# A change to a kernel

A Trainium2 kernel in Tile for eight cores. Each change is traced through the code before it is run; then its result is given, and at the end why.

## The reference

~~~python
import numpy as np
import jax
import jax.numpy as jnp
def _softmax(x, axis=-1):
    return jax.nn.softmax(x, axis=axis)
def _gelu(x):
    return jax.nn.gelu(x, approximate=True)
def _silu(x):
    return jax.nn.silu(x)
def _sigmoid(x):
    return jax.nn.sigmoid(x)
def _layernorm(x, axis=-1, eps=1e-5):
    m = jnp.mean(x, axis=axis, keepdims=True)
    v = jnp.var(x, axis=axis, keepdims=True)
    return (x - m) / jnp.sqrt(v + eps)
def _scatter_add(tgt, idx, src, axis=0):
    return tgt.at[idx].add(src)
def _segment_sum(src, seg, n):
    return jax.ops.segment_sum(src, seg, n)
kernel_name = 'mk_adj_preln_d1_adj_512_981dc4'
def setup_float32(seed: int = 0):
    np.random.seed(seed)
    _w = jnp.asarray
    def _rec_inputs():
        import jax
        import jax.numpy as jnp
        _gk = jax.random.key(0)
        x = 7.22e-05 + 1 * jax.random.normal(jax.random.fold_in(_gk, 1), (16, 1024, 512), jnp.float32)
        _a = jax.random.bernoulli(jax.random.fold_in(_gk, 2), 0.00390625, (16, 1024, 1024))
        _a = jnp.logical_or(_a, jnp.swapaxes(_a, -1, -2))
        _a = jnp.logical_or(_a, jnp.eye(1024, dtype=bool))
        _af = _a.astype(jnp.float32)
        _af = _af * jax.random.uniform(jax.random.fold_in(_gk, 3), (16, 1024, 1024), jnp.float32, 0.05, 1)
        adj = _af
        return x, adj
    x, adj = _rec_inputs()
    def _L0_gnn_setup():
        import jax, jax.numpy as jnp
        import numpy as np
        B, N, D = (8, 2048, 512)
        key = jax.random.key(0)
        ks = jax.random.split(key, 8)
        scale = 0.5 / np.sqrt(D)
        x = jax.random.normal(ks[0], (B, N, D), dtype=jnp.float32)
        adj = jax.random.uniform(ks[1], (B, N, N), dtype=jnp.float32)
        Wq_w = jax.random.normal(ks[2], (D, D), dtype=jnp.float32) * scale
        Wk_w = jax.random.normal(ks[3], (D, D), dtype=jnp.float32) * scale
        Wv_w = jax.random.normal(ks[4], (D, D), dtype=jnp.float32) * scale
        Wq_b = jnp.zeros((D,), dtype=jnp.float32)
        Wk_b = jnp.zeros((D,), dtype=jnp.float32)
        Wv_b = jnp.zeros((D,), dtype=jnp.float32)
        return {'x': x, 'adj': adj, 'Wq_w': Wq_w, 'Wq_b': Wq_b, 'Wk_w': Wk_w, 'Wk_b': Wk_b, 'Wv_w': Wv_w, 'Wv_b': Wv_b}
    _L0_gnn_all = _L0_gnn_setup()
    _L0_gnn_in = {k: v for k, v in _L0_gnn_all.items() if k in ('Wq_w', 'Wq_b', 'Wk_w', 'Wk_b', 'Wv_w', 'Wv_b', )}
    del _L0_gnn_all
    return {
        "x": x,
        "adj": adj,
        "L0_gnn_Wq_w": _L0_gnn_in["Wq_w"],
        "L0_gnn_Wq_b": _L0_gnn_in["Wq_b"],
        "L0_gnn_Wk_w": _L0_gnn_in["Wk_w"],
        "L0_gnn_Wk_b": _L0_gnn_in["Wk_b"],
        "L0_gnn_Wv_w": _L0_gnn_in["Wv_w"],
        "L0_gnn_Wv_b": _L0_gnn_in["Wv_b"],
    }
def reference_float32(x, adj, L0_gnn_Wq_w, L0_gnn_Wq_b, L0_gnn_Wk_w, L0_gnn_Wk_b, L0_gnn_Wv_w, L0_gnn_Wv_b):
    import jax
    import jax.numpy as jnp
    def _L0_gnn_ref(x, adj, Wq_w, Wq_b, Wk_w, Wk_b, Wv_w, Wv_b):
        import jax, jax.numpy as jnp
        import numpy as np
        B, N, D = (8, 2048, 512)
        query = jnp.einsum('bnd,od->bno', x, Wq_w) + Wq_b
        keyt = jnp.einsum('bnd,od->bno', x, Wk_w) + Wk_b
        value = jnp.einsum('bnd,od->bno', x, Wv_w) + Wv_b
        weight = jnp.einsum('bqd,bkd->bqk', query, keyt)
        weight = adj * jnp.exp(weight)
        weight = weight / jnp.sum(weight, axis=2, keepdims=True)
        return jnp.einsum('bqk,bkd->bqd', weight, value)
    h = jnp.maximum(_layernorm(x, axis=-1), 0.0)
    x = x + _L0_gnn_ref(h, adj, L0_gnn_Wq_w, L0_gnn_Wq_b, L0_gnn_Wk_w, L0_gnn_Wk_b, L0_gnn_Wv_w, L0_gnn_Wv_b)
    return x
_drawn_inputs = setup_float32
def setup_float32(seed=0):
    import zlib
    import numpy as np
    out = dict(_drawn_inputs(seed))
    spreads = {'L0_gnn_Wq_b': (0.0, 0.1), 'L0_gnn_Wk_b': (0.0, 0.1), 'L0_gnn_Wv_b': (0.0, 0.1)}
    factors = {}
    for name, (base, spread) in spreads.items():
        noise = np.random.default_rng([zlib.crc32(name.encode()), seed]).standard_normal(out[name].shape)
        drawn = base * np.exp(spread * noise) if base else spread * noise
        out[name] = jnp.asarray(drawn.astype(out[name].dtype))
    for name, factor in factors.items():
        out[name] = (out[name] * factor).astype(out[name].dtype)
    return out
def setup_inputs():
    return {k: jnp.asarray(v).astype(jnp.bfloat16) for k, v in setup_float32(0).items()}
def reference(**inputs):
    out = reference_float32(**{k: v.astype(jnp.float32) for k, v in inputs.items()})
    return jax.tree.map(lambda v: v.astype(jnp.bfloat16), out)
~~~

## The kernel

This version passes the check below.

~~~python
from concourse import mybir, bass
from concourse.libnrt import ArmIdentity
from concourse.kernels.custom_comms.operand import get_peer_info
from concourse.masks import make_identity
BF = mybir.dt.bfloat16
F32 = mybir.dt.float32
ALU = mybir.AluOpType
AF = mybir.ActivationFunctionType
ET = mybir.EngineType
N, D, EPS = 1024, 512, 1e-5
P = "L0_gnn_"
ALL = [list(range(8))]
def input_shard_spec():
    s = ("core_a", "core_b", "hbm")
    return {"x": (s, None, None), "adj": (s, None, None)}
def kernel(tc, ins, outs):
    nc = tc.nc
    x, adj, out = ins["x"], ins["adj"], outs[0]
    ov = out.rearrange("(r b) (t p) d -> r b t p d", r=8, p=128)
    pa = {}
    for k in range(128):
        a = ArmIdentity(k, n=128)
        pa[a.logical] = a.pa
    with (
        tc.tile_pool(name="const", bufs=1) as const,
        tc.tile_pool(name="recvp", bufs=1) as recvp,
        tc.tile_pool(name="work", bufs=2) as work,
        tc.tile_pool(name="small", bufs=4) as small,
        tc.tile_pool(name="psmm", bufs=4, space=bass.MemoryType.PSUM) as psmm,
        tc.tile_pool(name="psu", bufs=2, space=bass.MemoryType.PSUM) as psu,
        tc.tile_pool(name="psr", bufs=2, space=bass.MemoryType.PSUM) as psr,
    ):
        hrT = const.tile([128, 4, 4, 2, 4, 32], BF, name="hrT")
        warm = hrT[:].rearrange("p e c u a s -> p (e c u a s)")[:, 0:512]
        nc.vector.memset(warm, 0.0)
        ident = const.tile([128, 128], BF, name="ident")
        make_identity(nc, ident[:])
        ones = const.tile([128, 1], BF, name="ones")
        nc.vector.memset(ones[:], 1.0)
        epst = const.tile([128, 1], F32, name="epst")
        nc.vector.memset(epst[:], EPS)
        mhalf = const.tile([128, 8], F32, name="mhalf")
        nc.vector.memset(mhalf[:], -0.5)
        wq = const.tile([128, 4, D], BF, name="wq")
        wk = const.tile([128, 4, D], BF, name="wk")
        wv = const.tile([128, 4, D], BF, name="wv")
        bq = const.tile([128, 4], BF, name="bq")
        bv = const.tile([128, D], BF, name="bv")
        x0p = [const.tile([128, 2, D], BF, name=f"x0p{g}") for g in range(4)]
        x1 = const.tile([128, 8, D], BF, name="x1")
        a4 = [[const.tile([128, 16, 256], BF, name=f"a4_{b}_{h}") for h in range(2)] for b in range(2)]
        recv = [recvp.tile([128, 7, D], BF, name=f"recv{k}") for k in range(8)]
        PAIRS = ((0, 1), (2, 3), (4, 5), (6, 7))
        def xt(b, t):
            if b == 1:
                return x1[:, t, :]
            g = next(g for g in range(4) if t in PAIRS[g])
            return x0p[g][:, PAIRS[g].index(t), :]
        xv = x.rearrange("b (t p) d -> b p t d", p=128)
        def load_x0(g):
            t = PAIRS[g][0]
            nc.sync.dma_start(x0p[g][:], xv[0, :, t:t + 2, :])
        def load_a(b, h):
            for q in range(4):
                src = adj[b, h * 512:(h + 1) * 512, q * 256:(q + 1) * 256].rearrange("(p r) c -> r p c", r=32)
                nc.sync.dma_start(a4[b][h][q * 32:(q + 1) * 32], src)
        wqv = ins[P + "Wq_w"].rearrange("(c p) d -> p c d", p=128)
        wkv = ins[P + "Wk_w"].rearrange("(c p) d -> p c d", p=128)
        wvv = ins[P + "Wv_w"].rearrange("(c p) d -> p c d", p=128)
        load_x0(0)
        for c in range(4):
            if c == 1:
                load_x0(1)
            nc.sync.dma_start(wq[:, c, :], wqv[:, c, :])
            nc.sync.dma_start(wk[:, c, :], wkv[:, c, :])
        nc.sync.dma_start(bq[:], ins[P + "Wq_b"].rearrange("(c p) -> p c", p=128))
        load_x0(2)
        load_x0(3)
        nc.sync.dma_start(wv[:], wvv)
        load_a(0, 0)
        nc.sync.dma_start(bv[:], ins[P + "Wv_b"][None, :].to_broadcast([128, D]))
        nc.sync.dma_start(x1[:], xv[1])
        load_a(0, 1)
        load_a(1, 0)
        load_a(1, 1)
        m = const.tile([128, 4, D], BF, name="m")
        wvt = const.tile([128, 4, D], BF, name="wvt")
        cb = const.tile([128, 4], F32, name="cb")
        mv0 = [const.tile([128, 2, 2], F32, name=f"mv0_{g}") for g in range(4)]
        rs0 = [const.tile([128, 2], F32, name=f"rs0_{g}") for g in range(4)]
        mv1 = const.tile([128, 8, 2], F32, name="mv1")
        rs1 = const.tile([128, 8], F32, name="rs1")
        nb1 = const.tile([128, 8], F32, name="nb1")
        hT = [const.tile([128, 4, N], BF, name=f"hT{b}") for b in range(2)]
        bgd = []
        def fill(n):
            for _ in range(n):
                if bgd:
                    bgd.pop(0)()
        def dummies(n):
            ps = psu.tile([128, 512], F32, name="u")
            for _ in range(n):
                nc.tensor.matmul(ps[:], warm[:, 0:128], warm, start=True, stop=True)
        def bn0(st, g, k):
            nc.vector.bn_stats(st[:, k, :], x0p[g][:, k, :])
        def agg0(st, g):
            for k in range(2):
                nc.vector.bn_aggr(mv0[g][:, k, :], st[:, k, :])
        def sqrt0(g):
            nc.scalar.activation(rs0[g][:], mv0[g][:, :, 1], AF.Sqrt, bias=epst[:])
        def stats0(g):
            st = small.tile([128, 2, 6], F32, name="st")
            for k in range(2):
                bn0(st, g, k)
            agg0(st, g)
            sqrt0(g)
        def norm0(g):
            nc.vector.reciprocal(rs0[g][:], rs0[g][:])
            res = []
            for k in range(2):
                hn = small.tile([128, D], BF, name="hn")
                nc.vector.tensor_scalar(hn[:], x0p[g][:, k, :], mv0[g][:, k, 0:1], rs0[g][:, k:k + 1], ALU.subtract, ALU.mult)
                res.append(hn)
            return res
        def transpose_h(T, hn, dve=False):
            hv = hT[0][:].rearrange("p c (t q s) -> p c t q s", t=8, q=4)
            ps = psu.tile([128, 4, 128], BF, name="u")
            for c in range(4):
                nc.tensor.transpose(ps[:, c, :], hn[:, c * 128:(c + 1) * 128], ident[:])
            t0 = (T % 2) * 4
            dst = hv[:, :, t0:t0 + 4, T // 2, :]
            src = ps[:].rearrange("p c (t s) -> p c t s", t=4)
            if dve:
                nc.vector.tensor_scalar(dst, src, 0.0, None, ALU.max)
            else:
                nc.scalar.activation(dst, src, AF.Relu)
        def make_m(pss, ocs):
            for oc in ocs:
                for dc in range(4):
                    nc.tensor.matmul(pss[dc][:], wq[:, oc, dc * 128:(dc + 1) * 128], wk[:, oc, :], start=oc == 0, stop=oc == 3)
        def make_cb():
            ps = psr.tile([128, 4], F32, name="rsum")
            for ec in range(4):
                for oc in range(4):
                    nc.tensor.matmul(ps[:, ec:ec + 1], wk[:, oc, ec * 128:(ec + 1) * 128], bq[:, oc:oc + 1], start=oc == 0, stop=oc == 3)
            nc.scalar.copy(cb[:], ps[:])
        def make_wvt(oc):
            ps = psmm.tile([128, 4, 128], BF, name="mm")
            for dc in range(4):
                nc.tensor.transpose(ps[:, dc, :], wv[:, oc, dc * 128:(dc + 1) * 128], ident[:])
            nc.scalar.copy(wvt[:, :, oc * 128:(oc + 1) * 128], ps[:])
        def make_g(b, gT, ib, nf=0, ecs=((0,), (1,), (2,), (3,)), mid=None):
            hv = hT[b][:].rearrange("p c (t q s) -> p c q t s", t=8, q=4)
            for grp in ecs:
                pss = {}
                for ec in grp:
                    ps = psmm.tile([128, 512], F32, name="mm")
                    pss[ec] = ps
                for dc in range(4):
                    for ec in grp:
                        nc.tensor.matmul(pss[ec][:], m[:, dc, ec * 128:(ec + 1) * 128], hv[:, dc, ib * 2:ib * 2 + 2],
                                         start=dc == 0, stop=dc == 3)
                if mid:
                    mid()
                for ec in grp:
                    nc.scalar.activation(gT[:, ec, ib * 512:(ib + 1) * 512], pss[ec][:], AF.Identity, bias=cb[:, ec:ec + 1])
                    fill(nf)
        def make_v(b, v, ts, nf=0):
            for t in ts:
                ps = psmm.tile([128, D], F32, name="mm")
                for dc in range(4):
                    nc.tensor.matmul(ps[:], hT[b][:, dc, t * 128:(t + 1) * 128], wvt[:, dc, :], start=dc == 0, stop=dc == 3)
                nc.scalar.copy(v[:, t, :], ps[:])
                fill(nf)
        def transpose_a(b, q):
            at = work.tile([128, 8, 256], BF, name="at", bufs=3)
            def one(t):
                src = a4[b][q // 2][:, (q % 2) * 8:(q % 2) * 8 + 8, t * 32:(t + 2) * 32].rearrange("p a (t s) -> p t a s", t=2)
                nc.vector.transpose(at[:, t:t + 2, :].rearrange("p t (a r) -> p t a r", r=32), src)
            for t in range(0, 8, 2):
                bgd.append(lambda t=t: one(t))
            return at
        def scores(b, gT, at, i0, n, nf=1, defer=False):
            w = work.tile([128, 8, n], BF, name="w", bufs=3)
            k = 512 // n
            o = i0 % 256
            for t0 in range(0, 8, k):
                ps = psmm.tile([128, k, n], F32, name="mm")
                for t in range(k):
                    for dc in range(4):
                        nc.tensor.matmul(ps[:, t, :], hT[b][:, dc, (t0 + t) * 128:(t0 + t + 1) * 128], gT[:, dc, i0:i0 + n],
                                         start=dc == 0, stop=dc == 3)
                e = small.tile([128, k, n], BF, name="e", bufs=3)
                nc.scalar.activation(e[:], ps[:], AF.Exp)
                nc.vector.tensor_tensor(w[:, t0:t0 + k, :], e[:], at[:, t0:t0 + k, o:o + n], ALU.mult)
                fill(nf)
            ws = small.tile([128, n], BF, name="ws", bufs=3)
            r4 = at[:, 0:4, o:o + n]
            r2 = at[:, 0:2, o:o + n]
            done = []
            def fin():
                if not done:
                    done.append(1)
                    nc.vector.tensor_tensor(r4, w[:, 0:4, :], w[:, 4:8, :], ALU.add)
                    nc.vector.tensor_tensor(r2, r2, at[:, 2:4, o:o + n], ALU.add)
                    nc.vector.tensor_tensor(ws[:], at[:, 0, o:o + n], at[:, 1, o:o + n], ALU.add)
            if not defer:
                fin()
            return w, ws, fin
        def attend(b, wws, v, i0, n, nf=2, parts=1, after=None):
            w, ws, fin = wws
            fin()
            c = D // parts
            for k in range(n // 128):
                T = i0 // 128 + k
                r = psr.tile([128, 1], F32, name="rsum")
                ri = small.tile([128, 1], F32, name="ri")
                for h in range(parts):
                    u = psu.tile([128, c], F32, name="u")
                    for t in range(8):
                        nc.tensor.matmul(u[:], w[:, t, k * 128:(k + 1) * 128], v[:, t, h * c:(h + 1) * c], start=t == 0, stop=t == 7)
                        if h == 0 and t == (7 if parts == 2 else 3):
                            nc.tensor.matmul(r[:], ws[:, k * 128:(k + 1) * 128], ones[:], start=True, stop=True)
                            nc.vector.reciprocal(ri[:], r[:])
                    xo = xt(b, T)[:, h * c:(h + 1) * c]
                    nc.vector.scalar_tensor_tensor(xo, u[:], ri[:], xo, ALU.mult, ALU.add)
                    if after:
                        after()
                fill(nf)
        def ln1():
            def st1(t):
                st = small.tile([128, 2, 6], F32, name="st")
                for k in range(2):
                    nc.vector.bn_stats(st[:, k, :], x1[:, t + k, :])
                for k in range(2):
                    nc.vector.bn_aggr(mv1[:, t + k, :], st[:, k, :])
            def rs():
                nc.gpsimd.tensor_scalar_add(rs1[:], mv1[:, :, 1], EPS)
                nc.gpsimd.tensor_tensor(rs1[:], rs1[:], mhalf[:], ALU.pow)
                nc.gpsimd.tensor_tensor(nb1[:], mv1[:, :, 0], rs1[:], ALU.mult)
                nc.gpsimd.tensor_scalar_mul(nb1[:], nb1[:], -1.0)
            for t in range(0, 8, 2):
                bgd.append(lambda t=t: st1(t))
            bgd.append(rs)
        def ln1b():
            held = {}
            def nr(t):
                hr = small.tile([128, D], BF, name="hn")
                nc.scalar.activation(hr[:], x1[:, t, :], AF.Relu, bias=nb1[:, t:t + 1], scale=rs1[:, t:t + 1])
                held[t] = hr
            def tr(t):
                nc.vector.transpose(hrT[:, :, :, t % 2, t // 2, :].rearrange("p e c s -> p c e s"),
                                    held.pop(t)[:].rearrange("p (c e s) -> p c e s", c=4, s=32))
            def step(t):
                if t < 8:
                    nr(t)
                    nc.gpsimd.tensor_tensor(x1[:, t, :], x1[:, t, :], bv[:], ALU.add)
                if t > 0:
                    tr(t - 1)
            for t in range(9):
                bgd.append(lambda t=t: step(t))
            bgd.append(shuffle)
        def shuffle():
            dst = hT[1][:].rearrange("p c (u q z) -> p (c u) q z", u=2, q=4)
            src = hrT[:].rearrange("p e c u a s -> p e (c u) (a s)")
            for q in range(4):
                for e in range(4):
                    nc.sync.dma_start(dst[e * 32:(e + 1) * 32, :, q, :], src[q * 32:(q + 1) * 32, e])
        def exchange(b, pieces):
            with tc.collective(replica_groups=ALL, sems=len(pieces), alternate_barrier_sems=True, shared_outs=[r[:] for r in recv]) as cc:
                for arm in tc.SwitchCoreId([ET.Pool, ET.SP], n=128):
                    rank = arm.logical % 8
                    base = arm.logical - rank
                    if rank == 0:
                        cc.wait_entry_barrier(synchronizes=[recv[0][:]])
                        tot = sum(bin(get_peer_info(pa[base + r], pa[base]).peer_dma_mask).count("1") for r in range(1, 8))
                        for s, (k, lo, hi) in enumerate(pieces):
                            nc.sync.dma_start(ov[0, b, k][:, lo:hi], xt(b, k)[:, lo:hi])
                            cc.wait_inc(cc.sems[s], tot, acquire=[recv[k][:, :, lo:hi]])
                            nc.sync.dma_start(ov[1:8, b, k].rearrange("r p d -> p r d")[:, :, lo:hi], recv[k][:, :, lo:hi])
                    else:
                        to = get_peer_info(arm.pa, pa[base])
                        for s, (k, lo, hi) in enumerate(pieces):
                            cc.remote_dma(recv[k][:, rank - 1, lo:hi], xt(b, k)[:, lo:hi], remote_sem=cc.sems[s], pid=to.peer_pid,
                                          routing_id=to.peer_routing_id, dma_engine_mask=to.peer_dma_mask)
        def new_gv():
            return (work.tile([128, 4, N], BF, name="gT", bufs=1), work.tile([128, 8, D], BF, name="v"))
        def add_bv0(g):
            for k in range(2):
                nc.gpsimd.tensor_tensor(x0p[g][:, k, :], x0p[g][:, k, :], bv[:], ALU.add)
        with tc.manual_schedule(engines={ET.PE, ET.DVE, ET.Activation}):
            dummies(7)
            pss = []
            for dc in range(4):
                psm = psmm.tile([128, D], F32, name="mm")
                pss.append(psm)
            make_m(pss, (0, 1))
            stats0(0)
            stats0(1)
            h = norm0(0) + norm0(1)
            transpose_h(0, h[0])
            transpose_h(1, h[1])
            make_m(pss, (2,))
            transpose_h(2, h[2])
            transpose_h(3, h[3])
            make_m(pss, (3,))
            st2 = small.tile([128, 2, 6], F32, name="st")
            bn0(st2, 2, 0)
            nc.vector.tensor_copy(m[:, 0, :], pss[0][:])
            bn0(st2, 2, 1)
            agg0(st2, 2)
            for dc in range(1, 4):
                nc.scalar.copy(m[:, dc, :], pss[dc][:])
            sqrt0(2)
            stats0(3)
            g0, v0 = new_gv()
            h = norm0(2) + norm0(3)
            make_g(0, g0, 0, 0, ((0, 1),), make_cb)
            make_g(0, g0, 0, 0, ((2,),))
            transpose_h(4, h[0], True)
            transpose_h(5, h[1], True)
            make_g(0, g0, 0, 0, ((3,),))
            transpose_h(6, h[2], True)
            transpose_h(7, h[3], True)
            for oc in range(4):
                make_wvt(oc)
            dume = small.tile([128, 1], F32, name="dume", bufs=1)
            nc.scalar.activation(dume[:], epst[:], AF.Exp)
            for g in range(4):
                add_bv0(g)
            at0 = transpose_a(0, 0)
            ln1()
            at1 = transpose_a(0, 1)
            make_g(0, g0, 1, 2)
            ln1b()
            make_v(0, v0, range(8), 1)
            w0 = scores(0, g0, at0, 0, 256, 1)
            w1 = scores(0, g0, at1, 256, 256, 1)
            at2 = transpose_a(0, 2)
            attend(0, w0, v0, 0, 256, 2)
            fill(99)
            at3 = transpose_a(0, 3)
            w2 = scores(0, g0, at2, 512, 256, 0)
            attend(0, w1, v0, 256, 256, 2)
            fill(99)
            w3 = scores(0, g0, at3, 768, 256)
            at0 = transpose_a(1, 0)
            attend(0, w2, v0, 512, 256)
            fill(99)
            g1, v1 = new_gv()
            make_g(1, g1, 0)
            attend(0, w3, v0, 768, 256)
            at1 = transpose_a(1, 1)
            make_g(1, g1, 1, 1)
            exchange(0, [(k, 0, D) for k in range(8)])
            fill(99)
            ats = [at0, at1]
            w = scores(1, g1, at0, 0, 128)
            make_v(1, v1, range(8))
            for T in range(1, 8):
                wn = scores(1, g1, ats[T // 2], T * 128, 128, defer=True)
                if T in (1, 3):
                    ats.append(transpose_a(1, 2 + T // 2))
                attend(1, w, v1, (T - 1) * 128, 128, parts=2 if T == 7 else 1, after=wn[2])
                fill(99)
                w = wn
            attend(1, w, v1, 896, 128, parts=2)
            exchange(1, [(k, 0, D) for k in range(6)] + [(k, lo, lo + 256) for k in (6, 7) for lo in (0, 256)])
~~~

## The check

Each version is built for the chip and then run in the instruction-level simulator with its race detector on. The run must end, and the outputs must be finite and agree with the reference within bounds. A version can fail by a data race, a semaphore race, a deadlock, NaN or inf, wrong values, a read of memory that it has not written, or a refusal by the build. The simulator fills memory that was never written with NaN and refuses most reads of bytes that still belong to an earlier tile. Tile gives a tile its slot at its first write; tiles of one tag take their slots in the order in which the code first writes them, while other ready work may be reordered; a deadlock over slots is found when the kernel is built.

## Change 1, to the kernel above

~~~diff
--- before.py
+++ after.py
@@ -67,12 +67,11 @@
         wqv = ins[P + "Wq_w"].rearrange("(c p) d -> p c d", p=128)
         wkv = ins[P + "Wk_w"].rearrange("(c p) d -> p c d", p=128)
         wvv = ins[P + "Wv_w"].rearrange("(c p) d -> p c d", p=128)
-        load_x0(0)
         for c in range(4):
-            if c == 1:
-                load_x0(1)
             nc.sync.dma_start(wq[:, c, :], wqv[:, c, :])
             nc.sync.dma_start(wk[:, c, :], wkv[:, c, :])
+            if c < 2:
+                load_x0(c)
         nc.sync.dma_start(bq[:], ins[P + "Wq_b"].rearrange("(c p) -> p c", p=128))
         load_x0(2)
         load_x0(3)
@@ -122,9 +121,9 @@
                 nc.vector.tensor_scalar(hn[:], x0p[g][:, k, :], mv0[g][:, k, 0:1], rs0[g][:, k:k + 1], ALU.subtract, ALU.mult)
                 res.append(hn)
             return res
-        def transpose_h(T, hn, dve=False):
+        def transpose_h(T, hn, dve=False, pool=None):
             hv = hT[0][:].rearrange("p c (t q s) -> p c t q s", t=8, q=4)
-            ps = psu.tile([128, 4, 128], BF, name="u")
+            ps = pool.tile([128, 4, 128], BF, name="mm") if pool else psu.tile([128, 4, 128], BF, name="u")
             for c in range(4):
                 nc.tensor.transpose(ps[:, c, :], hn[:, c * 128:(c + 1) * 128], ident[:])
             t0 = (T % 2) * 4
@@ -180,9 +179,9 @@
             for t in range(0, 8, 2):
                 bgd.append(lambda t=t: one(t))
             return at
-        def scores(b, gT, at, i0, n, nf=1, defer=False):
+        def scores(b, gT, at, i0, n, nf=1, defer=False, k=None):
             w = work.tile([128, 8, n], BF, name="w", bufs=3)
-            k = 512 // n
+            k = k or 512 // n
             o = i0 % 256
             for t0 in range(0, 8, k):
                 ps = psmm.tile([128, k, n], F32, name="mm")
@@ -207,25 +206,25 @@
             if not defer:
                 fin()
             return w, ws, fin
-        def attend(b, wws, v, i0, n, nf=2, parts=1, after=None):
+        ris = {}
+        def attend(b, wws, v, i0, n, nf=2, parts=1, hs=None):
             w, ws, fin = wws
-            fin()
             c = D // parts
             for k in range(n // 128):
                 T = i0 // 128 + k
-                r = psr.tile([128, 1], F32, name="rsum")
-                ri = small.tile([128, 1], F32, name="ri")
-                for h in range(parts):
+                for h in hs or range(parts):
                     u = psu.tile([128, c], F32, name="u")
                     for t in range(8):
                         nc.tensor.matmul(u[:], w[:, t, k * 128:(k + 1) * 128], v[:, t, h * c:(h + 1) * c], start=t == 0, stop=t == 7)
                         if h == 0 and t == (7 if parts == 2 else 3):
+                            fin()
+                            r = psr.tile([128, 1], F32, name="rsum")
+                            ri = small.tile([128, 1], F32, name="ri")
+                            ris[b, T] = ri
                             nc.tensor.matmul(r[:], ws[:, k * 128:(k + 1) * 128], ones[:], start=True, stop=True)
                             nc.vector.reciprocal(ri[:], r[:])
                     xo = xt(b, T)[:, h * c:(h + 1) * c]
-                    nc.vector.scalar_tensor_tensor(xo, u[:], ri[:], xo, ALU.mult, ALU.add)
-                    if after:
-                        after()
+                    nc.vector.scalar_tensor_tensor(xo, u[:], ris[b, T][:], xo, ALU.mult, ALU.add)
                 fill(nf)
         def ln1():
             def st1(t):
@@ -274,10 +273,17 @@
                     if rank == 0:
                         cc.wait_entry_barrier(synchronizes=[recv[0][:]])
                         tot = sum(bin(get_peer_info(pa[base + r], pa[base]).peer_dma_mask).count("1") for r in range(1, 8))
+                        own = list(pieces)
+                        def put_own(n):
+                            for k, lo, hi in own[:n]:
+                                nc.sync.dma_start(ov[0, b, k][:, lo:hi], xt(b, k)[:, lo:hi])
+                            del own[:n]
+                        put_own(1)
                         for s, (k, lo, hi) in enumerate(pieces):
-                            nc.sync.dma_start(ov[0, b, k][:, lo:hi], xt(b, k)[:, lo:hi])
                             cc.wait_inc(cc.sems[s], tot, acquire=[recv[k][:, :, lo:hi]])
                             nc.sync.dma_start(ov[1:8, b, k].rearrange("r p d -> p r d")[:, :, lo:hi], recv[k][:, :, lo:hi])
+                            if k < 6 or hi < D:
+                                put_own(1)
                     else:
                         to = get_peer_info(arm.pa, pa[base])
                         for s, (k, lo, hi) in enumerate(pieces):
@@ -289,39 +295,41 @@
             for k in range(2):
                 nc.gpsimd.tensor_tensor(x0p[g][:, k, :], x0p[g][:, k, :], bv[:], ALU.add)
         with tc.manual_schedule(engines={ET.PE, ET.DVE, ET.Activation}):
-            dummies(7)
+            dummies(5)
             pss = []
             for dc in range(4):
                 psm = psmm.tile([128, D], F32, name="mm")
                 pss.append(psm)
-            make_m(pss, (0, 1))
-            stats0(0)
-            stats0(1)
-            h = norm0(0) + norm0(1)
+            make_m(pss, (0, 1, 2))
+            st0 = small.tile([128, 2, 6], F32, name="st")
+            st1 = small.tile([128, 2, 6], F32, name="st")
+            bn0(st0, 0, 0)
+            bn0(st0, 0, 1)
+            agg0(st0, 0)
+            sqrt0(0)
+            bn0(st1, 1, 0)
+            h = norm0(0)
             transpose_h(0, h[0])
             transpose_h(1, h[1])
-            make_m(pss, (2,))
-            transpose_h(2, h[2])
-            transpose_h(3, h[3])
             make_m(pss, (3,))
-            st2 = small.tile([128, 2, 6], F32, name="st")
-            bn0(st2, 2, 0)
-            nc.vector.tensor_copy(m[:, 0, :], pss[0][:])
-            bn0(st2, 2, 1)
-            agg0(st2, 2)
-            for dc in range(1, 4):
+            bn0(st1, 1, 1)
+            agg0(st1, 1)
+            sqrt0(1)
+            h = norm0(1)
+            transpose_h(2, h[0], True)
+            transpose_h(3, h[1], True)
+            for dc in range(4):
                 nc.scalar.copy(m[:, dc, :], pss[dc][:])
-            sqrt0(2)
+            stats0(2)
             stats0(3)
             g0, v0 = new_gv()
             h = norm0(2) + norm0(3)
             make_g(0, g0, 0, 0, ((0, 1),), make_cb)
-            make_g(0, g0, 0, 0, ((2,),))
+            make_g(0, g0, 0, 0, ((2,), (3,)))
             transpose_h(4, h[0], True)
             transpose_h(5, h[1], True)
-            make_g(0, g0, 0, 0, ((3,),))
-            transpose_h(6, h[2], True)
-            transpose_h(7, h[3], True)
+            transpose_h(6, h[2], True, psmm)
+            transpose_h(7, h[3], True, psmm)
             for oc in range(4):
                 make_wvt(oc)
             dume = small.tile([128, 1], F32, name="dume", bufs=1)
@@ -355,14 +363,18 @@
             exchange(0, [(k, 0, D) for k in range(8)])
             fill(99)
             ats = [at0, at1]
-            w = scores(1, g1, at0, 0, 128)
+            wl = [scores(1, g1, at0, 0, 128)]
             make_v(1, v1, range(8))
-            for T in range(1, 8):
-                wn = scores(1, g1, ats[T // 2], T * 128, 128, defer=True)
+            for T in range(1, 6):
+                wl.append(scores(1, g1, ats[T // 2], T * 128, 128))
                 if T in (1, 3):
                     ats.append(transpose_a(1, 2 + T // 2))
-                attend(1, w, v1, (T - 1) * 128, 128, parts=2 if T == 7 else 1, after=wn[2])
+                attend(1, wl[T - 1], v1, (T - 1) * 128, 128)
                 fill(99)
-                w = wn
-            attend(1, w, v1, 896, 128, parts=2)
+            wl.append(scores(1, g1, ats[3], 768, 128))
+            attend(1, wl[5], v1, 640, 128)
+            attend(1, wl[6], v1, 768, 128, parts=2, hs=(0,))
+            wl.append(scores(1, g1, ats[3], 896, 128, defer=True, k=2))
+            attend(1, wl[6], v1, 768, 128, parts=2, hs=(1,))
+            attend(1, wl[7], v1, 896, 128, parts=2)
             exchange(1, [(k, 0, D) for k in range(6)] + [(k, lo, lo + 256) for k in (6, 7) for lo in (0, 256)])
~~~

### Trace

1. The diff, hunk by hunk.
 - Loads: `load_x0(0)` and `load_x0(1)` move behind the `wq`/`wk` loads of c = 0 and 1.
 - `transpose_h`: an optional `pool`, which takes its PSUM tile from tag "mm" instead of "u".
 - `scores`: an optional `k`, the number of key tiles per PSUM tile.
 - `attend`: `fin()`, `r` and `ri` move inside the `h == 0` branch; `ri` is kept in `ris[b, T]`; `hs` picks the halves; `after` goes.
 - `exchange`: rank 0's own stores go through `own` and `put_own`.
 - Opening: `dummies(5)`, `st0`/`st1` split, transposes and copies of `m` reordered, T = 6 and 7 in `psmm`.
 - Ending: a list `wl`, tile 6 attended in two halves around the scores of tile 7.

2. Loads. Is any x0 group lost? c = 0 calls `load_x0(0)`, c = 1 calls `load_x0(1)`, and `load_x0(2)`, `load_x0(3)` stay. All four groups are written, and the readers `bn_stats` depend on the tiles.

3. Opening, PSUM slots. `pss` takes all four "mm" slots. `dummies` takes one "u" slot and T0 the other. T1 takes the slot of the dummies, which nothing reads; T2 takes T0's, read by the Relu emitted earlier. The next "mm" tiles are ec0 and ec1 of `make_g`, whose slots are freed by `nc.scalar.copy(m[:, dc, :], pss[dc][:])`, earlier in the text and dependent on `make_m(pss, (3,))`. Then ec2, ec3, T6 and T7 reuse slots read by earlier scalar copies and by the Identity activations. T6 and T7 are [128, 4, 128] BF, 1 KiB, inside one 2 KiB bank. Every old reader precedes the new writer in program order, so no slot cycle forms.

4. Opening, data. Does `make_g(0, g0, 0, ...)` read parts of `hT[0]` not yet written? It reads `hv[:, dc, 0:2]`, q = 0 and 1. `transpose_h` writes q = `T // 2`, so T = 0..3, all emitted before. ib = 1 reads q = 2 and 3, T = 4..7, which precede `make_g(0, g0, 1, 2)`. `hn` has four buffers: two from group 0, two from group 1, then groups 2 and 3 reuse them after transposes already emitted. `norm0(1)` follows `sqrt0(1)`, which follows both `bn0(st1, 1, ...)` and `agg0`. The VectorE `tensor_scalar` from PSUM to SBUF has one PSUM input, which the Trainium skill's PSUM page allows.

5. `scores` with k = 2, n = 128: t0 = 0, 2, 4, 6; `ps` is [128, 2, 128] F32, 1 KiB; `e` is smaller than its slot. Two groups share a bank, each opened by `start=dc == 0`. The skill's PSUM page says a start clears the bits over the bank, which would damage only a group still open. Group t = 0 has finished at dc = 3 before t = 1 starts, so the data stands.

6. `attend`. For T = 6, `hs=(0,)`: u is [128, 256]; at t = 7 `fin()` is a no-op, `r` and `ri` are written, `ris[1, 6]` is set and the first 256 columns are updated. Then `hs=(1,)` skips the branch and reads `ris[1, 6]`; no other "ri" tile is written between. For T = 7, `fin()` was deferred: it runs at h = 0, t = 7, ahead of the matmul that reads `ws`. With n = 256 and k = 1 of the b = 0 calls, `ris` gets its own T. `hs or range(parts)` gives (0,) or (1,) as intended.

7. Does the earlier `fin()` in `scores` destroy a live part of `at`? It overwrites `at[:, 0:4, o:o+n]`, the window that the same call has just multiplied. Tile T + 1 uses the other 128 columns. `w` and `ws` have three slots; at T = 7 the live ones are wl[6] and wl[7], two. `ats[3]` is queued at T = 3, drained by `fill(99)`, and its slot is that of b = 1's at0, last touched in T = 1.

8. `exchange`, own stores. Previously every piece had its own `nc.sync.dma_start(ov[0, b, k]...)`. Now `put_own(1)` runs once before the loop, and again under `if k < 6 or hi < D`. Is each piece stored? Exchange 0 has pieces (k, 0, 512), k = 0..7.
 - Before the loop: piece k = 0 stored, 7 left.
 - s = 0: k = 0 < 6, piece 1 stored. s = 3: piece 4 stored. s = 5: k = 5 < 6, piece 6 stored, 1 left.
 - s = 6: k = 6 is not below 6 and hi = 512 is not below D = 512, so nothing.
 - s = 7: the same, nothing.
 Seven stores are made for eight pieces. `ov[0, 0, 7]` remains in `own` and the list is dropped.

9. Could the variable `k` be altered by `put_own`? Its `for k, lo, hi` is local to that function, so the loop's k stands.

10. Exchange 1 has ten pieces. One is stored before the loop, six at s = 0..5, which reaches (6, 0, 256). At s = 6, (6, 0, 256): hi = 256 < 512, so (6, 256, 512) is stored. At s = 7: nothing. At s = 8, (7, 0, 256): (7, 0, 256) is stored. At s = 9, (7, 256, 512): nothing. Nine of ten; `ov[0, 1, 7][:, 256:512]` is left out too.

11. Does another line write those bytes? The received rows go to `ov[1:8, b, k]`, which excludes r = 0. The other ranks only send into `recv`. No other line writes `out`. So 128 rows of 512 columns for b = 0, and 128 rows of 256 columns for b = 1, keep whatever the output held at the start.

12. The remaining part of `exchange`: `wait_inc` per `cc.sems[s]` is unchanged in count and order, and delaying own stores reads `x0p`/`x1` tiles that are not rewritten after `attend` (the b = 0 bias additions come earlier). No new wait can block.

13. Weighing. The opening, the PSUM slots and the split attend close by program order. The own stores fall one short in each exchange, on every schedule. Memory never written is filled with NaN by the simulator, and no kernel instruction reads those output bytes; they appear when the outputs are tested for finite values. The forecast is NaN in the output, with finite wrong values as the alternative should the output buffer start otherwise.

Verdict before the run: it produces NaN or inf (chance of passing: 3 in 100).

### Result

The version gave wrong values.

~~~text
AssertionError: relative error 1.086798e-01 > 2e-2
assert 0.1086798237527566 < 0.02
~~~

## Trying a fix

Steps 8 and 10 found it: `own` keeps one piece per exchange. The 98,304 elements missing out of 8,388,608 give a root share of 0.1083 if they read as zero with typical magnitudes, near the message's 0.1087. A flush of `own` after the loop supplies both stores.

~~~diff
--- before.py
+++ after.py
@@ -285,4 +285,5 @@
                             if k < 6 or hi < D:
                                 put_own(1)
+                        put_own(len(own))
                     else:
                         to = get_peer_info(arm.pa, pa[base])
~~~

The flush stores (7, 0, 512) for b = 0 and (7, 256, 512) for b = 1, so all 8 and all 10 pieces reach `ov[0, b]`, each once. Its destinations are disjoint from `ov[1:8, b, k]`, and its sources are final after `attend`. No tile, semaphore or count is added. The missing share accounts for nearly all of the reported error, so a second value fault is unlikely. Chance of passing: 93 in 100.

The patched version passed the check.

The pass confirms that the two missing stores were the fault, and the patch cures it: eight and ten pieces are now popped, each once. It adds no `wait_inc`. It gives up issuing the last own store of each exchange ahead of the last received-row store. Calling `put_own(1)` without the condition would mend the same place. The change's other hunks passed together, none alone; the patched version was not run on a chip.

## Why change 1 failed

The deciding rule comes from the code: each piece must leave `own` once, through a store. The calls of `put_own` must therefore pop as many pieces as the list holds, for both callers. Before the change the own store stood inside the loop over `pieces`, one per trip, so no count could fall short.

A chip would be harmed too: no instruction of the failing version writes those bytes, so they keep what the buffer held (not run).

The trace in hindsight. Steps 8, 10 and 11 found the cause, and their counts of seven of eight and nine of ten hold on recount. Step 13 failed in turning it into an outcome: "Memory never written is filled with NaN by the simulator". It took that statement to cover the output tensor in DRAM. The result was a finite relative error, so the NaN fill did not show there.

The page did not print how the output starts, but the size for a start of zeros was computable from the missing share. Step 13 named finite wrong values only as the alternative, and did no such sum.

Step 7's "Tile T + 1 uses the other 128 columns" holds only for even T; after an odd T the next tile reads another `at` tile, so its conclusion still stands. Step 7's slot for `ats[3]` holds on recount: it is that of b = 1's `at0`, last read by the scores at T = 1. The trace named no second fault, and the patched version's pass showed none.

To carry over. When stores are moved from one per loop trip to a queue drained under a condition, count pops against pieces for every caller's list. Then judge separately what an unwritten output holds, since the NaN fill did not show in this output.
